# A change to a kernel

A Trainium2 kernel in Tile. Each change is traced through the code before it is run; then its result is given, and at the end why.

## The inputs

From the reference program:

~~~python
kernel_name = 'mk_gnn_resnorm_d1_gnn_r8_2b60a8'
~~~

The reference program's inputs, by name, type and shape:

~~~text
x: float32 [1250, 512]
src: int32 [40000]
dst: int32 [40000]
edge_attr_3: float32 [40000, 3]
edge_weight: float32 [40000]
L0_gnn_W1: float32 [128, 128]
L0_gnn_b1: float32 [128]
L0_gnn_W2: float32 [20, 384]
L0_gnn_b2: float32 [384]
L0_gnn_W3: float32 [128, 384]
L0_gnn_b3: float32 [384]
L0_gnn_U: float32 [128, 128]
L0_gnn_V: float32 [128, 128]
L0_gnn_Wu1: float32 [256, 128]
L0_gnn_bu1: float32 [128]
L0_gnn_Wu2: float32 [128, 384]
L0_gnn_bu2: float32 [384]
~~~

## The kernel

This version passes the check below. Parts that the changes do not touch are left out, as marked.

~~~python
import itertools
import math
from contextlib import ExitStack
import numpy as np
import concourse.bass as bass
import concourse.tile as tile
from concourse import mybir
from concourse._compat import with_exitstack
F32 = mybir.dt.float32
F16 = mybir.dt.float16
BF16 = mybir.dt.bfloat16
F32R = mybir.dt.float32r
# ... lines 13 to 16 left out
PSUM = bass.MemoryType.PSUM
P = 128
# ... lines 19 to 31 left out
CPG = 4
# ... lines 33 to 35 left out
GSPAN = CPG * SHARE
# ... lines 37 to 41 left out
REC = 8
GROUP = 4
# ... lines 44 to 71 left out
):
    nc = tc.nc
    n_nodes, width = x.shape
    n_edges = src.shape[0]
    NB = -(-n_nodes // P)
    tail = n_nodes - (NB - 1) * P
    NCH = -(-n_edges // CHUNK)
    NGR = -(-NCH // CPG)
    NCP = NGR * CPG
# ... lines 81 to 84 left out
    sh.n_nodes, sh.width, sh.n_edges, sh.NB, sh.tail = n_nodes, width, n_edges, NB, tail
# ... lines 86 to 94 left out
    front = front_scope.enter_context(tc.tile_pool(name="front", bufs=1))
# ... lines 96 to 108 left out
    def numbers(shape, pattern, base, step, name):
        t = const.tile(shape, F32, name=name)
        nc.gpsimd.iota(
            t, pattern=pattern, base=base, channel_multiplier=step,
# ... lines 113 to 123 left out
    sh.nodes = const.tile([P, NB * width], F32, name="nodes")
    sh.xt = sh.nodes.rearrange("p (b f) -> p b f", f=width)
# ... lines 126 to 129 left out
    assert all(0 <= inside - (SHARE * c - MARGIN) < WIN for c in range(full, NCP))
# ... lines 131 to 136 left out
    size = CPG * (V + 2 * C)
    sh.more = const.tile([P, 3 * size], F32, name="more")
    sh.rooms = [
        t[:, k * size : (k + 1) * size].rearrange("p (t f) -> p t f", t=CPG)
# ... lines 141 to 147 left out
    load_all_nodes(nc.scalar, slice(V, width))
# ... lines 149 to 192 left out
    sh.basis = const.tile([P, TPC * CPG, FEAT], F32, name="basis")
    nc.gpsimd.memset(sh.basis[:, :, N_RBF:], 0.0)
    nc.gpsimd.memset(sh.basis[:, :, N_RBF], 1.0)
    sh.node_x = const.tile([P, width], F32, name="node_x")
    nc.gpsimd.memset(sh.node_x, 0.0)
    sh.ones, sh.ident, sh.lane, sh.part, sh.half_n = ones, ident, lane, part, half_n
    sh.carried = fields.tile([P, NGR, TPC * CPG, CARRY], F32, name="carried")
    sh.attr, sh.local = sh.carried[:, :, :, :3], sh.carried[:, :, :, 3]
    sh.weight = fields.tile([P, NGR, TPC * CPG], F32, name="weight")
    sh.src_i = fields.tile([P, NGR, TPC * CPG], I32, name="src_i")
    sh.src_f = fields.tile([P, NGR, TPC * CPG], F32, name="src_f")
    sh.table1 = tc.dram_tile([NB * P, V + 2 * C], F32, name="table1")
    sh.table2 = tc.dram_tile([NB * P, width], F32, name="table2")
    def by_tile(ps, t, col, per, to, bufs=2):
# ... lines 207 to 210 left out
        nc.scalar.copy(
            to.rearrange("p g (i j) -> p i g j", i=TPC),
            tp[:, :, :NCP].rearrange("p i (g j) -> p i g j", j=CPG),
# ... lines 214 to 217 left out
    def turn_s(blocks):
# ... lines 219 to 223 left out
        nc.scalar.copy(s_t[:, :n], tp[:, :n])
        return s_t[:, :n]
    def inner_layer(s_t, blocks):
        step = blocks[1] - blocks[0]
        hp = ps_front.tile([C, 4 * P], F32, name="pp", bufs=4)[:, : len(blocks) * P]
        nc.tensor.matmul(hp, sh.w1_sb, s_t, start=True, stop=True)
        nc.scalar.activation(
            by_block[:, blocks[0] : blocks[-1] + 1 : step, :],
# ... lines 232 to 255 left out
    assert NB == 10
# ... lines 257 to 286 left out
    ends = front.tile([NCP, 2], F32)
    nc.vector.tensor_reduce(ends[:, 0:1], local_r, AX.X, ALU.min)
    make_rows((2,))
    inner_layer(next_s, (5, 6, 7, 8))
    nc.vector.tensor_reduce(ends[:, 1:2], local_r, AX.X, ALU.max)
    misses = front.tile([NCP, 1], F32)
    nc.vector.tensor_scalar(ends[:, 1:2], ends[:, 1:2], float(WIN - 1), None, op0=ALU.is_gt)
    nc.vector.scalar_tensor_tensor(
        misses, ends[:, 0:1], 0.0, ends[:, 1:2], op0=ALU.is_lt, op1=ALU.max
# ... lines 296 to 331 left out
def load_nodes(engine, sh, to, first, end, cols, at=0):
# ... lines 333 to 372 left out
def second_table(tc, sh):
    nc = tc.nc
    NB, width, x1, ident = sh.NB, sh.width, sh.x1, sh.ident
    with tc.tile_pool(name="upd1", bufs=1) as one, tc.tile_pool(
        name="upd2", bufs=1
    ) as two, tc.tile_pool(name="ps_upd", bufs=1, space=PSUM) as ps_upd:
        vu = one.tile([P, NB, V], F32)
        vv = one.tile([P, NB, V], F32)
        s_t, length = (
            sh.more[:, first : first + NB * P].rearrange("p (b n) -> p b n", b=NB)
            for first in (NB * width, NB * (width + P))
        )
        for b in range(NB):
# ... lines 386 to 390 left out
            nc.scalar.copy(s_t[:, b, :], tp[:, 3, :])
# ... lines 392 to 399 left out
            nc.scalar.copy(vu[:, b, :], vu_p.rearrange("p i c -> p (i c)"))
# ... lines 401 to 406 left out
            nc.scalar.copy(vv[:, b, :], vv_flat)
# ... lines 408 to 413 left out
        for b in range(NB):
# ... lines 415 to 430 left out
            row = two.tile([P, width], F32)
# ... lines 432 to 459 left out
def first_table(tc, sh):
    nc = tc.nc
    NB = sh.NB
    with tc.tile_pool(name="node1", bufs=1) as one, tc.tile_pool(
        name="node2", bufs=2
    ) as two, tc.tile_pool(name="ps_node", bufs=2, space=PSUM) as ps_node:
# ... lines 466 to 482 left out
def table_row(nc, sh, pp, b, row):
    nc.scalar.copy(row[:, V:], pp[:, C:])
# ... lines 485 to 490 left out
def windowed(tc, sh):
    nc = tc.nc
    NB, NGR, NCH, width = sh.NB, sh.NGR, sh.NCH, sh.width
# ... lines 494 to 496 left out
    BANK = 512
    EPG = TPC * CPG
    CASTS = 2
    FADES = 4
    assert NP == PARTS * LOW and P == 2 * GSPAN and WIN == 2 * SHARE and NGR == 2 * NB
    assert NB * width == 2 * CPG * (V + 2 * C)
    assert LOW == 2 * P and PARTS * REACH <= BANK and sh.n_nodes + MARGIN <= NP
    def lanes(g, i, j):
        c = g * CPG + j
# ... lines 506 to 510 left out
    NT = len(batches)
    def tiles(g, i):
        return [j for j in range(CPG) if lanes(g, i, j)]
# ... lines 514 to 521 left out
    def group_rows(g):
        return max(j + 1 for j in range(CPG) if lanes(g, 0, j)) * WIN
    def last_tile(g, j):
        return max(i for i in range(TPC) if lanes(g, i, j))
    resid = tc.dram_tile([NP, width], F32, name="resid")
    spilled = tc.dram_tile([(NB + 2) * P, width], F32, name="spilled")
    counts = sh.counts
    by_group = counts.rearrange("s (p h) n -> s h p n", h=2)
    with tc.tile_pool(name="msg", bufs=4) as pool, tc.tile_pool(
        name="rbf", bufs=1
    ) as rbf, tc.manual_schedule(), ExitStack() as banks:
        number = sh.number
        turn = pool.tile([P, 2, EPG, N_RBF], F32, name="turn", bufs=1)
        upper, lower = (
            pool.tile([P, NB, width], F32R, name=name, bufs=1) for name in ("upper", "lower")
# ... lines 537 to 569 left out
        def split_sources(step):
            if step == 0:
# ... lines 572 to 589 left out
        sums = {1: pool.tile([P, width], F32, name="sums_1", bufs=2)}
        def work():
            return ps_work.tile([P, BANK], F32, name="work")
# ... lines 593 to 596 left out
        def gather(t, behind=None):
            g, i = batches[t]
            rows_t = next(rooms)
            for j in tiles(g, i):
                n = lanes(g, i, j)
                got = nc.gpsimd.indirect_dma_start(
# ... lines 603 to 605 left out
                    in_offset=bass.IndirectOffsetOnAxis(
                        ap=sh.src_i[:n, g, i * CPG + j : i * CPG + j + 1], axis=0
# ... lines 608 to 637 left out
        def spare_columns(links):
            spare = links[:, PARTS * REACH :]
            assert N_RBF + FADES * EPG <= BANK - PARTS * REACH
            nc.scalar.copy(spare[:, :N_RBF], sh.half_n)
            halves.append(spare[:, :N_RBF])
            return spare[:, N_RBF : N_RBF + FADES * EPG]
        def bring_fades(g):
            n = min(FADES, NGR - g) * EPG
            nc.scalar.copy(fades_at[:, :n], fade[:, g * EPG : g * EPG + n])
# ... lines 647 to 654 left out
        def carry(g):
            nc.scalar.copy(basis[:, :, N_RBF + 1 : N_RBF + 1 + CARRY], sh.carried[:, g])
        def turn_basis(g):
            tp = work()
            for i in range(TPC):
                nc.tensor.transpose(
                    tp[:, i * P : (i + 1) * P],
                    basis[:, i * CPG : (i + 1) * CPG, :].rearrange("p t f -> p (t f)"), ident,
                )
            turned[g] = pool.tile([P, TPC, P], F32, name="basis_t", bufs=2)
            nc.scalar.copy(turned[g].rearrange("p i e -> p (i e)"), tp)
# ... lines 666 to 671 left out
        def make_hot(t):
            hots[t] = pool.tile([P, CPG, WIN], F32, name="hot", bufs=2)
            spread[t] = pool.tile([P, CPG, 3, WIN], F32, name="spread", bufs=2)
            clear_rest(t, hots[t])
            clear_rest(t, spread[t])
            for js, n, m in runs(*batches[t]):
                shape = [m, n, WIN]
                nc.vector.tensor_tensor(
                    hots[t][:m, js, :],
                    lane[:m, None, :WIN].to_broadcast(shape),
                    eb[:m, js, V + 3 : V + 4].to_broadcast(shape),
                    op=ALU.is_equal,
                )
        def make_spread(t):
            for js, n, m in runs(*batches[t]):
                shape = [m, n, 3, WIN]
                nc.vector.tensor_mul(
                    spread[t][:m, js],
                    hots[t][:m, js, None, :].to_broadcast(shape),
                    eb[:m, js, V : V + 3, None].to_broadcast(shape),
                )
        def distances(t):
            g, i = batches[t]
            onehots[t] = pool.tile([P, CPG, P], F16, name="one", bufs=3)
            for j in tiles(g, i):
                e = g * EPG + i * CPG + j
# ... lines 698 to 700 left out
        def mark_sources(t):
            g, i = batches[t]
            for j in tiles(g, i):
                e = g * EPG + i * CPG + j
# ... lines 705 to 708 left out
        def edge_factors(t):
            g, i = batches[t]
            for j in tiles(g, i):
                rows = slice(j * FEAT, j * FEAT + N_RBF + 1 + CARRY)
                made = nc.tensor.matmul(
                    eb[:, j, : V + CARRY], turned[g][rows, i, :], sh.w2_sb[rows, :],
# ... lines 715 to 717 left out
        def messages(t):
# ... lines 719 to 721 left out
            for js, n, m in runs(g, i):
                nc.vector.tensor_mul(msg[:m, js, V:], msg[:m, js, V:], eb[:m, js, C:V])
            make_spread(t)
            for js, n, m in runs(g, i):
                nc.vector.tensor_mul(
                    msg[:m, js, :V].rearrange("p t (k c) -> p t k c", k=3),
                    msg[:m, js, :V].rearrange("p t (k c) -> p t k c", k=3),
                    eb[:m, js, None, :C].to_broadcast([m, n, 3, C]),
# ... lines 730 to 732 left out
        def make_pair(t):
            g, i = batches[t]
            pair = pool.tile([P, CPG, PARTS * WIN], F16, name="pair", bufs=2)
            for js, n, m in runs(g, i):
                e = g * EPG + i * CPG + js.start
# ... lines 738 to 747 left out
        def add_messages(t):
            g, i = batches[t]
            if i == 0:
                aggs[g] = ps_sum.tile([P, width], F32, name="agg")
            agg, msg, js = aggs[g], msgs.pop(t), tiles(g, i)
            for j in js:
                nc.tensor.matmul(
                    agg[j * WIN : (j + 1) * WIN, :], hots[t][:, j, :],
                    msg[:, j, :width], start=(i == 0), stop=False, skip_group_check=True,
                )
            for c in range(3):
                for j in js:
                    nc.tensor.matmul(
                        agg[j * WIN : (j + 1) * WIN, c * C : (c + 1) * C],
                        spread[t][:, j, c, :], msg[:, j, width:],
# ... lines 763 to 765 left out
        def count_links(t):
# ... lines 767 to 769 left out
            adj, one, pair, js = adjs[g], onehots.pop(t), pairs.pop(t), tiles(g, i)
            to = adj[:, : PARTS * REACH].rearrange("s (p n) -> s p n", n=REACH)
# ... lines 772 to 785 left out
        def close_group(g):
            agg, rows = aggs.pop(g), group_rows(g)
            if g % 2 == 0:
                assert rows == P
                sums[g] = pool.tile([P, width], F32, name="sums_0", bufs=1)
                nc.scalar.copy(sums[g], agg)
            else:
                if rows < KEPT:
                    assert rows == P - WIN
                    nc.vector.memset(sums[g][rows:KEPT, :], 0.0)
                own = min(rows, KEPT)
                nc.scalar.copy(sums[g][:own, :], agg[:own, :])
            adj = links(g)
            if g + 1 < NGR:
                passed[g + 1] = pool.tile([P, PARTS, REACH - GSPAN], F32, name="passed", bufs=1)
                nc.scalar.copy(passed[g + 1], adj[:, :, GSPAN:])
            high = pool.tile([P, PARTS, GSPAN], F32, name="high", bufs=1)
            nc.scalar.activation(
                high, adj[:, :, :GSPAN], AF.Identity, scale=1.0 / PACK, bias=magic[:, 0:1]
            )
            nc.scalar.activation(kept(g, 1), high, AF.Identity, bias=magic[:, 1:2])
            if g % 2 and g + 2 < NGR:
                assert rows == P
                sums[g + 2] = pool.tile([P, width], F32, name="sums_1", bufs=2)
                nc.scalar.copy(sums[g + 2][P - WIN :, :], agg[P - WIN :, :])
# ... lines 811 to 824 left out
        def sum_block(b, k):
            if k == 0:
                blks[b] = (
                    work() if b < NB - 1 else ps_sum.tile([P, BANK], F32, name="begun")
# ... lines 829 to 833 left out
        def fetch_nodes(b):
            rows = sh.n_nodes + MARGIN - b * P
            nc.gpsimd.memset(node_x[rows // 32 * 32 :, :], 0.0)
            load_nodes(nc.sync, sh, node_x[:, None, :], b, b + 1, slice(0, width), b)
# ... lines 838 to 850 left out
        def keep_part(b, k):
            rows = slice(k * QUARTER, (k + 1) * QUARTER)
            after_factors(nc.sync.dma_start(
                resid[b * P + rows.start : b * P + rows.stop, :], sh.h_t[rows, :width]
            ))
        def take_block(b):
            blk, xb = blks.pop(b), node_x
            x1 = pool.tile([P, width], F32, name="x1", bufs=2)
# ... lines 859 to 865 left out
        def keep_rest(b):
            both = sh.h_t[:, :width]
# ... lines 868 to 874 left out
        def turn_nodes(b):
            tp = work() if b < NB - 1 else ps_sum.tile([P, width], F32, name="agg")
# ... lines 877 to 881 left out
            nc.scalar.copy(x_t.rearrange("p i n -> p (i n)"), tp)
            upd[b] = [x_t]
        def times_u(b):
            x_t = upd[b][0]
            vu_p = work() if b < NB - 1 else ps_sum.tile([P, BANK], F32, name="adj")
# ... lines 887 to 893 left out
        def keep_vu(b):
            vu = pool.tile([P, V], F32, name="vu", bufs=1)
            nc.scalar.copy(vu, upd[b][1])
            upd[b][1] = vu
        def times_uv(b):
            x_t = upd[b][0]
            vv_p = work() if b < NB - 1 else ps_sum.tile([P, BANK], F32, name="begun")
# ... lines 901 to 907 left out
            if b < NB - 1:
                vv = pool.tile([P, V], F32, name="vv", bufs=1)
                nc.scalar.copy(vv, vv_p[:, :V])
# ... lines 911 to 927 left out
                nc.tensor.transpose(tp[:, :P], square, ident)
            else:
                over_parts(tp[:, :P], square, True)
            upd[b].append(tp)
        def ready_root():
            nc.scalar.activation(rooted, quarter, AF.Sqrt)
        def root(b):
            tp = upd[b].pop()
            n_t = pool.tile([C, P], F32, name="n_t", bufs=1)
            nc.scalar.activation(n_t, tp[:, :P], AF.Sqrt)
            upd[b].append(n_t)
        def hidden(b):
            x_t, vu, vv, n_t = upd[b]
            hp = work()
            nc.tensor.matmul(hp[:, :P], sh.wu1_sb[:, 0, :], n_t, start=True, stop=False)
            nc.tensor.matmul(hp[:, :P], sh.wu1_sb[:, 1, :], x_t[:, 3, :], start=False, stop=True)
            upd[b] = [hp, vu, vv]
        def curve(b):
            hp = upd[b][0]
            h_t = pool.tile([C, P], F32, name="h_t", bufs=1)
            nc.scalar.activation(h_t, hp[:, :P], AF.Silu, bias=sh.bu1_sb)
            if b == NB - 1:
                keep_vu(b)
            upd[b] = upd[b][1:] + [h_t]
        def layer(out, h_t, h, stop):
            bias = sh.bias[:, V + h * C : V + (h + 1) * C]
            nc.tensor.matmul(out, sh.ones_r, bias, start=True, stop=False)
            nc.tensor.matmul(out, h_t, sh.wu2_sb[:, h, :], start=False, stop=stop)
        def factors(b):
            vu, vv, h_t = upd[b]
            sp = work()
            if b == NB - 1:
                nc.tensor.matmul(sp[:, : 2 * C], sh.ones_r, sh.bias[:, V:], start=True, stop=False)
                nc.tensor.matmul(
                    sp[:, : 2 * C], h_t, sh.wu2_sb.rearrange("p h c -> p (h c)"),
                    start=False, stop=True,
                )
                upd[b] = [vu, vv, sp[:, C : 2 * C], sp[:, :C]]
                return
            layer(sp[:, :C], h_t, 0, True)
            s1 = pool.tile([P, C], F32, name="s1", bufs=1)
            nc.scalar.copy(s1, sp[:, :C])
            upd[b].append(s1)
        def scale_row(b):
            vu, vv, h_t, s1 = upd[b]
            row = x1s[b][:, :V]
            nc.vector.tensor_mul(
                row.rearrange("p (c k) -> p c k", k=3),
                vu.rearrange("p (c k) -> p c k", k=3),
                s1[:, :, None].to_broadcast([P, C, 3]),
            )
        def dot_row(b):
            vu, vv, h_t, s1 = upd[b]
            prod = pool.tile([P, V], F32, name="square", bufs=1)
            nc.vector.tensor_mul(prod, x1s[b][:, :V], vv)
            upd[b] = [h_t, prod]
        def end_row(b):
            h_t, prod = upd.pop(b)
            s = x1s[b][:, V:]
            if b == NB - 1:
                for to in upper[:, b, V:], s:
                    nc.vector.tensor_add(to, prod, h_t)
                part_row(b, 1)
                ended.append(
                    nc.vector.tensor_sub(lower[:, b, V:], s, upper[:, b, V:].bitcast(F32))
                )
                return
            sp = work()
            if b in by_vector:
                layer(sp[:, :C], h_t, 1, True)
                nc.vector.tensor_add(s, prod, sp[:, :C])
                return
            layer(sp[:, :C], h_t, 1, False)
            over_parts(sp[:, :C], prod, False)
            nc.scalar.copy(x1s[b][:, V:], sp[:, :C])
        def part_row(b, k):
            cols = slice(0, width if b < NB - 1 else V)
            to = upper[:, b, cols]
            if k == 0:
                nc.scalar.copy(to, x1s[b][:, cols])
            else:
                nc.vector.tensor_sub(lower[:, b, cols], x1s[b][:, cols], to.bitcast(F32))
        accs, rest, ended = {}, {}, []
        ACCS = 1 + 2 + CPG
        def accumulator(b):
            if b == ACCS + 1:
                return work()
            if b in (0, ACCS):
# ... lines 1016 to 1024 stand in the diff
        def rows_from(ap, first, n):
            return ap[first * P : (first + n) * P, :].rearrange("(n p) f -> p n f", p=P)
        def load_begun(first):
            n = min(5, len(chains) - first)
            to = five_rows()
            nc.sync.dma_start(to[:, :n, :], rows_from(spilled, first, n))
            for k in range(n):
                partial.setdefault(row_order[first + k][0], []).append(to[:, k, :])
        def load_rest(first):
            n = min(5, NB - 1 - first)
            to = five_rows()
            nc.sync.dma_start(to[:, :n, :], rows_from(resid, first, n))
            for k in range(n):
                b = first + k
                rest[b] = to[:, k, :]
        def add_begun(bs):
            for b in bs:
                for part in partial.pop(b):
                    behind_rows(nc.gpsimd.tensor_add(rest[b], rest[b], part))
        def behind_rows(made):
            if ended:
                tc.add_manual_dep(
                    made.ins, ended[0].ins.name, sync,
                    reason="so that DVE ends the last rows with no other engine at its ports",
                )
        casts = {}
        def cast_counts(copy, name, bufs, size, blocks):
            to = pool.tile([P, size, P], F32R, name=name, bufs=bufs)
            n = 0
            for begin, end, b, wide in blocks:
                m = (end - begin) * wide
                view = counts[:, begin:end, b * P : (b + wide) * P]
                if wide > 1:
                    assert end == begin + 1
                    view = view.rearrange("s a (b n) -> s (a b) n", n=P)
                cast = copy(to[:, n : n + m, :], view)
                behind_rows(cast)
                for k in range(m):
                    casts[(begin, b + k) if wide > 1 else (begin + k, b)] = to[:, n + k, :]
                n += m
        def products(acc, b, first, end, start, stop):
            for a in range(first, end):
                for k, rows in enumerate((upper, lower)):
                    nc.tensor.matmul(
                        acc, casts[a, b], rows[:, a, :],
                        start=(start and a == first and k == 0),
                        stop=(stop and a == end - 1 and k == 1),
                    )
        begun, partial = {}, {}
        def begin_out(chain, a):
            b, begin, end = chain
            if a == begin:
                accs[b] = ps_sum.tile([P, BANK], F32, name="begun")
            products(accs[b], b, a, a + 1, a == begin, a == end - 1)
            if a == end - 1:
                to = pool.tile([P, width], F32, name="begun", bufs=1)
                nc.scalar.copy(to, accs.pop(b))
                n = row_order.index(chain)
                nc.sync.dma_start(spilled[n * P : (n + 1) * P, :], to)
        def add_out(b, first, end):
            new = b not in accs
            if new:
                accs[b] = accumulator(b)
            products(accs[b], b, first, end, new, end == NB)
        ending = {}
        def end_out(b):
            row = rest.pop(b)
            nc.vector.tensor_add(row, row, accs.pop(b))
            stats = pool.tile([P, 6], F32, name="stats")
            nc.vector.bn_stats(stats, row)
            moments = pool.tile([P, 2], F32, name="moments")
            nc.vector.bn_aggr(moments, stats)
            scale = pool.tile([P, 2], F32, name="scale")
            nc.scalar.activation(scale[:, 0:1], moments[:, 1:2], AF.Sqrt, bias=eps)
            nc.scalar.activation(scale[:, 1:2], moments[:, 0:1], AF.Identity, scale=-1.0)
            ending[b] = row, scale, moments[:, 0:1]
        def norm_out(b, engine=None):
            row, scale, mean = ending.pop(b)
            nc.vector.reciprocal(scale[:, 0:1], scale[:, 0:1])
            if engine is None:
# ... lines 1105 to 1118 left out
        last_step = {}
        for t, (g, _) in enumerate(batches):
            last_step[g] = t
        first, early, late, dve, mid = {}, {}, {}, {}, {}
        def at(when, step, rank, fn, *args):
            when.setdefault(step, []).append((rank, fn, args))
        for g in range(NGR):
            end = last_step[g] + 1
            at(early, end, 0, close_group, g)
            at(dve, end, 5, low_counts, g)
        for t in range(NT):
            if t + 1 < NT:
                at(first, t, 9, distances, t + 1)
                at(early, t, 5, mark_sources, t + 1)
        for g in range(1, NGR, 2):
            base, n = 4 * g - 4, min(2, NGR - g)
            at(dve, max(0, base - 3), 4, make_turns, g, n, 0)
            at(dve, max(0, base - 2), 5, make_turns, g, n, 1)
            at(dve, base - 1 if base else 1, 6, make_turns, g, n, 2)
            at(dve, base + 1, 7, make_turns, g, n, 3)
            at(dve, base + 2, 5, make_basis, g)
            at(early, base + 2, 7, carry, g)
            at(first, base + 3, 1, turn_basis, g)
            if n > 1:
                at(dve, base + 3, 4, make_basis, g + 1)
                at(early, base + 3, 7, carry, g + 1)
                at(early, base + 5, 1, turn_basis, g + 1)
        begins, ends = [], {}
        for b in range(NB):
            begin = last_step[2 * b + 1] + 1
            begins.append(begin)
            if b < NB - 1:
                assert begin == 8 * b + 8
                at(late, begin, 1, sum_block, b, 0)
                at(first, begin + 1, 1, sum_block, b, 1)
                links_at = (
                    (dve, 1, 1, take_block), (dve, 2, 6, keep_rest), (early, 3, 6, turn_nodes),
                    (early, 4, 1, times_u), (late, 4, 1, times_uv), (late, 5, 1, lengths),
                    (first, 6, 3, root), (late, 6, 1, hidden), (first, 7, 1, curve),
                    (late, 7, 1, factors), (dve, 8, 1, scale_row),
                    (dve, 9 if begin + 10 < NT else 8, 3, dot_row),
                )
                last = (early, 10, 6)
            else:
                at(late, begin - 2, 9, sum_block, b, 0)
                at(late, begin, 1, sum_block, b, 1)
                links_at = (
                    (dve, 0, 3, take_block), (dve, 1, 2, keep_rest), (early, 1, 6, turn_nodes),
                    (early, 2, 1, times_uv), (late, 2, 1, times_u), (late, 3, 1, lengths),
                    (first, 4, 3, root), (early, 4, 1, hidden), (first, 5, 1, curve),
                    (early, 5, 1, factors), (dve, 6, 1, scale_row),
                    (dve, 6, 1, dot_row),
                )
                last = (first, 7, 1)
            if b in by_vector:
                for step in (4, 8) if b < NB - 1 else (2, 6):
                    if b < NB - 1 and step == 4:
                        at(first, begin + step + 1, 0, add_parts, b)
                    else:
                        at(dve, begin + step, 4, add_parts, b)
            if b < NB - 1:
                for k in range(4):
                    at(mid, begin - 5 + k, 1, fetch_part, b, k)
            else:
                at(dve, begin - 3, 9, fetch_nodes, b)
            if b < NB - 2:
                for k in range(4):
                    at(mid, begin + 7 + k // 2, 2, keep_part, b, k)
            for when, step, rank, fn in links_at:
                at(when, begin + step, rank, fn, b)
            when, step, rank = last
            if begin + step < NT:
                ends[b] = end = begin + step
                at(when, end, rank, end_row, b)
                parts = (first, end + 1, 2), (dve, end + 1, 6)
            else:
                ends[b] = end = begin + min(step, 9)
                at(first, end, 1, end_row, b)
                parts = ((dve, end, 9),) * 2 if b < NB - 1 else ((dve, end - 1, 2),)
            if b == NB - 3:
                parts = parts[0], (dve, NT - 1, 9)
            if b == NB - 2:
                parts = parts[0], (dve, begins[b] + 10, 5)
# ... lines 1202 to 1222 stand in the diff
            if a == chain[1]:
                block = (a, chain[2], chain[0], 1)
                at(dve, step - 1, 9, cast_counts, nc.scalar.copy, "cast", CASTS, NB - 1, [block])
            at(when, step, 8, begin_out, chain, a)
            after = step + 1 if a == chain[2] - 1 else step
        at(early, NT, 1, ready_root)
        at(dve, NT - 4, 2, load_rest, 0)
# ... lines 1230 to 1241 stand in the diff
            (early, 0, 1), (late, 0, 2), (early, 1, 1), (late, 2, 1), (late, 3, 1),
            (late, 4, 2), (early, 5, 3), (late, 5, 7),
        )
        left = iter(units)
        for when, step, n in spare:
            for b, a in itertools.islice(left, n):
                at(when, NT + step, 7, add_out, b, a, a + 1)
        assert next(left, None) is None
        copy = nc.gpsimd.tensor_copy
        at(
            dve, NT + 2, 8, cast_counts, copy, "cast_last", 1, NB + 2,
# ... lines 1253 to 1263 stand in the diff
                fn(*args)
        att_r, wgt_r = sh.att_r, sh.wgt_r
        def turn_u():
            tp = work()
            nc.tensor.transpose(tp[:, :C], sh.u_sb, ident)
            ut = pool.tile([C, P], F32, name="n_t", bufs=1)
            nc.scalar.copy(ut, tp[:, :C])
            upd["ut"] = ut
        def make_uv():
            tp = work()
            nc.tensor.matmul(tp[:, :C], upd.pop("ut"), sh.v_sb, start=True, stop=True)
            nc.scalar.copy(uv_sb, tp[:, :C])
        at(late, 1, 1, turn_u)
        at(late, 2, 1, make_uv)
        def turn_weights():
            sh.by_tile(ps_rows, wgt_r, 0, 1, sh.weight)
        def turn_attr(k):
            sh.by_tile(ps_rows, att_r, k, 3, sh.attr[:, :, :, k])
        uv_sb = pool.tile([C, C], F32, name="uv", bufs=1)
        with tc.tile_pool(name="ps_rows", bufs=1, space=PSUM) as ps_rows:
            turn_weights()
            ratios()
            cosines()
            for k in range(4):
                make_turns(0, 1, k)
            for k in range(3):
                turn_attr(k)
            fades(0)
            fades(1)
            make_basis(0)
            carry(0)
            split_sources(0)
            split_sources(1)
            nc.vector.memset(sums[1][P - WIN :, :], 0.0)
        ps_work = banks.enter_context(tc.tile_pool(name="ps_work", bufs=1, space=PSUM))
        ps_sum = banks.enter_context(tc.tile_pool(name="ps_sum", bufs=1, space=PSUM))
        eb = ps_work.tile([P, CPG, BANK], F32, name="eb")
        all_links = ps_sum.tile([P, BANK], F32, name="adj")
        fades_at = spare_columns(all_links)
        turn_basis(0)
        bring_fades(1)
        for g in range(1 + FADES, NGR, FADES):
            at(early, 4 * g - 3, 6, bring_fades, g)
        distances(0)
        mark_sources(0)
        ahead = 4
        for t in range(min(ahead, NT)):
            gather(t)
        edge_factors(0)
        for t in range(max(*first, *early, *late, *dve, *mid) + 1):
            if t < NT:
                messages(t)
            run(first, t)
            if 1 <= t <= NT:
                add_messages(t - 1)
                count_links(t - 1)
            run(early, t)
            if t + 1 < NT:
                made = edge_factors(t + 1)
            if t + ahead < NT:
                gather(t + ahead, made if t + ahead < NT - 2 else None)
            run(mid, t)
            run(late, t)
            run(dve, t)
        assert NB == ACCS + 3
        soon_out = 0, 3, 4
        for k, rows in enumerate((upper, lower)):
            for b in soon_out:
# ... lines 1332 to 1340 stand in the diff
                store_out(order[k - 2], nc.sync)
            if k == NB - 1:
                norm_out(order[k - 1])
            end_out(order[k])
            for b in out_behind.get(order[k], ()):
                add_out(b, first_out.get(b, 0), NB)
        store_out(order[-2], nc.scalar)
        norm_out(order[-1], nc.vector)
        store_out(order[-1], nc.scalar)
def general(tc, sh):
    with ExitStack() as ctx:
        _general(ctx, tc, sh)
def _general(ctx, tc, sh):
    nc = tc.nc
    n_edges, width, NB = sh.n_edges, sh.width, sh.NB
    lane, ident = sh.lane, sh.ident
    nc.vector.memset(sh.xt[:, NB - 1, :], 0.0)
    nc.scalar.dma_start(
        sh.xt[:, : NB - 1, :], sh.x[: (NB - 1) * P, :].rearrange("(b p) f -> p b f", p=P)
    )
    nc.scalar.dma_start(sh.xt[: sh.tail, NB - 1, :], sh.x[(NB - 1) * P :, :])
    first_table(tc, sh)
    EP = max(p for p in range(1, P + 1) if n_edges % p == 0)
    EJ = n_edges // EP
    NG = n_edges // (GROUP * P) + NB
    NT = NG * GROUP
    edges = ctx.enter_context(tc.tile_pool(name="edges", bufs=1))
    sh.bu2_sb = edges.tile([P, 2, C], F32, name="bu2_sb")
    for h, first in ((0, 0), (1, 2 * C)):
        part_of = bass.AP(tensor=sh.bu2.tensor, offset=sh.bu2.offset + first, ap=[[0, P], [1, C]])
        nc.sync.dma_start(sh.bu2_sb[:, h, :], part_of)
    x1 = sh.x1 = sh.xt
    xt = sh.more[:, : NB * width].rearrange("p (b f) -> p b f", f=width)
    nc.vector.memset(xt[:, NB - 1, :], 0.0)
    nc.scalar.dma_start(
        xt[:, : NB - 1, :], sh.x[: (NB - 1) * P, :].rearrange("(b p) f -> p b f", p=P)
    )
    nc.scalar.dma_start(xt[: sh.tail, NB - 1, :], sh.x[(NB - 1) * P :, :])
    sort_scope = ctx.enter_context(ExitStack())
    sort_pool = sort_scope.enter_context(tc.tile_pool(name="sort", bufs=1))
    dst_i = sort_pool.tile([EP, EJ], I32)
    nc.sync.dma_start(dst_i, sh.dst.rearrange("(p j) -> p j", p=EP))
    src_e = sort_pool.tile([EP, EJ], I32)
    nc.sync.dma_start(src_e, sh.src.rearrange("(p j) -> p j", p=EP))
    attr_e = sort_pool.tile([EP, EJ, 3], F32)
    nc.sync.dma_start(attr_e, sh.edge_attr.rearrange("(p j) k -> p j k", p=EP))
    assert EJ <= sh.NGR * TPC * CPG
    weight_e = sh.weight.rearrange("p g t -> p (g t)")[:EP, :EJ]
    nc.sync.dma_start(weight_e, sh.edge_weight.rearrange("(p j) -> p j", p=EP))
    before = edges.tile([P, P], F32)
    diff = sort_pool.tile([P, P], I32)
    nc.gpsimd.iota(diff, pattern=[[1, P]], base=0, channel_multiplier=-1)
    nc.vector.tensor_scalar(before, diff, 0.0, None, op0=ALU.is_gt)
    ones = sort_pool.tile([P, EJ], F32)
    nc.vector.memset(ones, 1.0)
    group_no = edges.tile([P, NG], F32)
    nc.gpsimd.iota(
        group_no, pattern=[[1, NG]], base=0, channel_multiplier=0,
        allow_small_or_imprecise_dtypes=True,
    )
    zeros = sh.node_x
    records = tc.dram_tile([P * NT, REC], F32, name="records")
    sums1 = tc.dram_tile([NG * P, width], F32, name="sums1")
    sums2 = tc.dram_tile([NG * P, width], F32, name="sums2")
    slots = edges.tile([P, NT, REC], F32)
    nc.gpsimd.memset(slots, 0.0)
    nc.gpsimd.memset(slots[:, :, 3], 1.0)
    nc.gpsimd.memset(slots[:, :, 4], -1.0)
    nc.sync.dma_start(records.rearrange("(p t) f -> p t f", t=NT), slots)
    blk_i = sort_pool.tile([EP, EJ], I32)
    nc.vector.tensor_scalar(blk_i, dst_i, 7, None, op0=ALU.logical_shift_right)
    low_i = sort_pool.tile([EP, EJ], I32)
    nc.vector.tensor_scalar(low_i, dst_i, P - 1, None, op0=ALU.bitwise_and)
    rec_e = sort_pool.tile([EP, EJ, REC], F32)
    nc.gpsimd.memset(rec_e[:, :, 6:8], 0.0)
    nc.gpsimd.tensor_copy(rec_e[:, :, 0:3], attr_e)
    nc.gpsimd.tensor_copy(rec_e[:, :, 3], weight_e)
    nc.gpsimd.tensor_copy(rec_e[:, :, 4], low_i)
    nc.gpsimd.tensor_copy(rec_e[:, :, 5], src_e)
    assert EJ <= width
# ... lines 1421 to 1431 left out
    first = sort_pool.tile([EP, NB], F32)
    with tc.tile_pool(name="ps_sort", bufs=1, space=PSUM) as ps_sort:
# ... lines 1434 to 1455 left out
    slot = sort_pool.tile([EP, EJ], F32)
# ... lines 1457 to 1464 left out
    nc.vector.scalar_tensor_tensor(row_i, lane_i, float(NT), tile_i, op0=ALU.mult, op1=ALU.add)
# ... lines 1466 to 1487 left out
    got = nc.sync.dma_start(slots, records.rearrange("(p t) f -> p t f", t=NT))
# ... lines 1489 to 1491 left out
    src_i = edges.tile([P, NT], I32)
    nc.vector.tensor_copy(src_i, slots[:, :, 5])
    basis = edges.tile([P, NT, FEAT], F32)
# ... lines 1495 to 1497 left out
    TQ = NT // NQ
    with tc.tile_pool(name="rbf", bufs=2) as rbf:
        for q in range(NQ):
            ts = slice(q * TQ, (q + 1) * TQ)
            wave = waves(nc, rbf, turns(nc, rbf, slots[:, ts, 3], sh.half_n, TQ), TQ)
            damp(nc, rbf, slots[:, ts, 3], wave, basis[:, ts, :], TQ)
    def edge_sums(table, sums, begin, finish, add, pool, ps_agg):
# ... lines 1505 to 1507 left out
        def close_group(g):
            total_g = pool.tile([P, width], F32, name="total_g", bufs=4)
# ... lines 1510 to 1514 left out
        for step in range(NT + LAG):
            t = step
            if t < NT:
# ... lines 1518 to 1526 left out
                nc.vector.tensor_scalar(hots[t], lane, slots[:, t, 4:5], None, op0=ALU.is_equal)
            t = step - LAG
            if t >= 0:
                g, i = divmod(t, GROUP)
                if i == 0:
                    aggs[g] = ps_agg.tile([P, width], F32, name="agg")
# ... lines 1533 to 1538 left out
        for b in range(NB):
            block = pool.tile([P, width], F32, name="block", bufs=4)
# ... lines 1541 to 1547 left out
    with tc.tile_pool(name="msg", bufs=4) as pool, tc.tile_pool(
        name="ps_agg", bufs=2, space=PSUM
    ) as ps_agg, tc.tile_pool(name="ps_eb", bufs=4, space=PSUM) as ps_eb, tc.tile_pool(
        name="ps_bt", bufs=2, space=PSUM
    ) as ps_bt, tc.manual_schedule():
        basis_t, ebs, msgs = {}, {}, {}
        def turn_basis(g):
# ... lines 1555 to 1559 left out
            nc.scalar.copy(basis_t[g], tp)
        def edge_factors(t):
# ... lines 1562 to 1564 left out
            ebs[t] = ps_eb.tile([P, V], F32, name="eb")
# ... lines 1566 to 1569 left out
        def begin1(t, rows_t):
            if t + LEAD < NT:
                edge_factors(t + LEAD)
            eb = ebs.pop(t)
            msg = pool.tile([P, V + 2 * C], F32, name="msg")
            nc.vector.tensor_mul(msg[:, V:], rows_t[:, V:], eb[:, C:])
            along = pool.tile([P, V], F32, name="along")
            for k in range(3):
                nc.scalar.activation(
                    along[:, k * C : (k + 1) * C], msg[:, V + C :], AF.Copy,
                    scale=slots[:, t, k : k + 1],
                )
            nc.vector.tensor_mul(
                by_component(msg[:, :V]),
                by_component(rows_t[:, :V]),
                eb[:, None, :C].to_broadcast([P, 3, C]),
# ... lines 1586 to 1603 left out
    with tc.tile_pool(name="fin", bufs=3) as pool, tc.tile_pool(
        name="ps_fin", bufs=2, space=PSUM
    ) as ps_agg:
        nc.vector.tensor_add(xt, xt, x1)
        def add2(b, block):
            nc.vector.tensor_add(x1[:, b, :], xt[:, b, :], block)
            n = P if b < NB - 1 else sh.tail
            y = pool.tile([P, width], F32, name="y")
# ... lines 1612 to 1644 left out
~~~

## The check

Each version is built for the chip and then run in the instruction-level simulator with its race detector on. The run must end, and the outputs must be finite and agree with the reference within bounds. A version can fail by a data race, a semaphore race, a deadlock, NaN or inf, wrong values, a read of memory that it has not written, or a refusal by the build. The simulator fills memory that was never written with NaN and refuses most reads of bytes that still belong to an earlier tile. Tile gives a tile its slot at its first write; tiles of one tag take their slots in the order in which the code first writes them, while other ready work may be reordered; a deadlock over slots is found when the kernel is built.

## Change 1, to the kernel above

~~~diff
--- before.py
+++ after.py
@@ -1016,9 +1016,9 @@
                 return ps_sum.tile([P, width], F32, name="agg")
             if b in (1, ACCS + 2):
                 return ps_sum.tile([P, BANK], F32, name="adj")
-            if b == 2:
+            if b == CPG + 2:
                 return ps_sum.tile([P, BANK], F32, name="begun")
-            return eb[:, b - 3, :]
+            return eb[:, b - 2, :]
         def five_rows():
             to = next(rooms)
             return to.rearrange("p h f -> p (h f)").rearrange("p (n f) -> p n f", f=width)
@@ -1202,21 +1202,21 @@
             for k, (when, step, rank) in enumerate(parts):
                 at(when, step, rank, part_row, b, k)
         chains = (
-            (0, 0, 3), (1, 0, 3), (2, 0, 3), (3, 0, 4), (4, 0, 4), (5, 0, 5),
-            (0, 3, 5), (1, 3, 5), (6, 0, 6), (2, 3, 6), (7, 0, 7), (3, 4, 7),
+            (0, 0, 2), (0, 2, 3), (3, 0, 4), (1, 0, 4), (5, 0, 5), (2, 0, 5),
+            (4, 0, 6), (6, 0, 6), (0, 3, 7), (7, 0, 7), (8, 0, 6), (1, 4, 7),
         )
         row_order = sorted(chains)
         for b, _, end in row_order:
             begun[b] = end
         units = [(chain, a) for chain in chains for a in range(*chain[1:])]
         slots = (
-            (0, early), (1, late), (2, late), (3, late), (4, early),
+            (0, early), (0, late), (1, late), (2, late), (3, early), (3, late), (4, early),
             (4, late), (5, late), (6, late), (7, early), (7, late),
         )
         after = 0
-        free_slots = [(8 * c + step, when) for c in range(4, NB) for step, when in slots]
+        free_slots = [(8 * c + step, when) for c in range(3, NB) for step, when in slots]
         for chain, a in units:
-            ready = max(ends[a] + 2, last_step[2 * chain[0] + 1] + 4, after)
+            ready = max(ends[a] + 2, last_step[2 * chain[0] + 1] + 3, after)
             while free_slots[0][0] < ready:
                 free_slots.pop(0)
             step, when = free_slots.pop(0)
@@ -1230,12 +1230,12 @@
         for step, first_row in zip((NT - 2, NT - 1, NT + 1), range(0, len(chains), 5), strict=True):
             at(dve, step, 8, load_begun, first_row)
         at(dve, NT, 8, load_rest, 5)
-        for step, bs in ((NT, (0, 1)), (NT + 1, (3, 2))):
+        for step, bs in ((NT, (0, 3)), (NT + 1, (4, 1, 6))):
             at(dve, step, 10, add_begun, bs)
-        at(first, ends[NB - 1], 8, add_begun, (4, 5, 6))
-        at(first, ends[NB - 1], 10, add_begun, (7,))
+        at(first, ends[NB - 1], 8, add_begun, (5, 2, 7))
+        at(first, ends[NB - 1], 10, add_begun, (8,))
         old = NB - 1
-        soonest = (4, 5, 6, 3, 0)
+        soonest = (2, 3, 4, 5, 0)
         units = [(b, a) for b in soonest for a in range(begun[b], old - 1)]
         units += [(b, old - 1) for b in soonest]
         spare = (
@@ -1253,11 +1253,11 @@
             [(old, NB, 0, NB), (begun[ACCS], old, ACCS, 1)],
         )
         for when, step, rank, bs in (
-            (dve, NT - 2, 9, (4, 5)), (dve, NT - 2, 9, (6, 3, 0)), (first, ends[NB - 1], 0, (1, 2)),
+            (dve, NT - 2, 9, (2, 3)), (dve, NT - 2, 9, (4, 5, 0)), (first, ends[NB - 1], 0, (1, 6)),
             (first, ends[NB - 1], 9, (old,)), (first, ends[NB - 1], 11, (ACCS + 1,)),
         ):
             blocks = [(begun.get(b, 0), old, b, 1) for b in bs]
-            by = nc.scalar.copy if bs == (1, 2) else copy
+            by = nc.scalar.copy if bs == (1, 6) else copy
             at(when, step, rank, cast_counts, by, "cast", CASTS, NB - 1, blocks)
         def run(when, step):
             for _, fn, args in sorted(when.get(step, []), key=lambda task: task[0]):
@@ -1332,9 +1332,9 @@
                 nc.tensor.matmul(
                     accs[b], casts[old, b], rows[:, old, :], start=False, stop=(k == 1)
                 )
-        order = (0, 3, 4, 1, 2, 5, 6, ACCS, old, ACCS + 1)
-        first_out = {1: begun[1], 2: begun[2], 5: old, 6: old, ACCS: begun[ACCS]}
-        out_behind = {0: (1, 2), 4: (5, 6, ACCS), 1: (old, ACCS + 1)}
+        order = (0, 3, 4, 1, 6, 5, 2, ACCS, old, ACCS + 1)
+        first_out = {b: begun[b] for b in (1, 6, ACCS, ACCS + 1)} | {2: old, 5: old}
+        out_behind = {0: (1, 6), 4: (5, 2, ACCS), 1: (old, ACCS + 1)}
         for k in range(NB):
             if k > 1:
                 norm_out(order[k - 2])
~~~

### Trace

1. The diff, hunk by hunk.
 - `accumulator`: tag "begun" goes to b = CPG + 2 = 6, and `eb[:, b - 2, :]` serves the others.
 - `chains`: a new list of 12. `slots` gains (0, late) and (3, early), `free_slots` starts at c = 3, and the readiness offset goes from 4 to 3. This touches PSUM tag "begun", SBUF tags "cast" and "begun", and DRAM `spilled`.
 - `add_begun` lists and `soonest`: new block numbers.
 - Final casts: new block lists, tag "cast".
 - `order`, `first_out`, `out_behind`: new order of the output rows.

2. Accumulator banks. ACCS = 1 + 2 + 4 = 7 and NB = 10. Blocks 0 and 7 take "agg", 1 and 9 take "adj", 6 takes "begun", and 8 takes `work()`. Blocks 2, 3, 4, 5 take `eb` columns 0, 1, 2, 3. All four indices are inside CPG = 4 and distinct. The mapping is legal.

3. Chain coverage. Block 0 has 0-2, 2-3, 3-7; block 1 has 0-4, 4-7. The others have one chain from 0: 2 to 5, 3 to 4, 4 to 6, 5 to 5, 6 to 6, 7 to 7, 8 to 6. The sorted loop leaves `begun` = {0:7, 1:7, 2:5, 3:4, 4:6, 5:5, 6:6, 7:7, 8:6}. No source block is missed or doubled. `spilled` has NB + 2 = 12 blocks for 12 chains, and `range(0, 12, 5)` has three entries for the strict zip.

4. Final casts and units. Block lists (2, 3) need 4 + 5 = 9 columns, (4, 5, 0) need 3 + 4 + 2 = 9, (1, 6) need 5, (9) needs 9, and (8) needs 3, against size 9. "cast_last" needs 10 + 2 = 12 = NB + 2. `units` has 3 + 4 + 2 + 3 + 1 = 13, plus 5, so 18; `spare` sums to 1+2+1+1+1+2+3+7 = 18. These close.

5. Step numbers. `assert begin == 8 * b + 8` fixes last_step[2b+1] = 8b + 7 for b < 9. A turned basis of TPC × 128 columns is written into a 512-column `work()` tile, so a group has at most 4 batches. Groups 18 and 19 start at step 72, so NT is at most 80, and begins[9] = NT. For b ≤ 7, ends[b] = 8b + 18, giving 18, 26, 34, 42, 50, 58, 66, 74.

6. Does the smaller offset read counts too early? A chain for b is ready at 8b + 10, and its cast sits on `dve` at 8b + 9 or later. `close_group` and `low_counts` of group 2b + 1 stand at 8b + 8. The cast still follows both writers.

7. Slot allocation by hand. Each c has 0e, 0l, 1l, 2l, 3e, 3l, 4e, 4l, 5l, 6l, 7e, 7l.
 - (0,0,2): 24e, 28e. (0,2,3): 36e.
 - (3,0,4): 37l, 38l, 39e, then 44e (ends[3] + 2 = 44).
 - (1,0,4): 45l, 46l, 47e, 47l.
 - (5,0,5): ready 50: 50l, 51e, 51l, 52e, 52l.
 - (2,0,5): 53l, 54l, 55e, 55l, 56e.
 - (4,0,6): 57l, 58l, 59e, 59l, 60e, 60l.
 - (6,0,6): 61l, 62l, 63e, 63l, 64e, 64l.
 - (0,3,7): 65l, 66l, 67e, then 68e (ends[6] + 2 = 68).
 - (7,0,7): 69l, 70l, 71e, 71l, 72e, 72l, 73l.
 - (8,0,6): 74l, 75e, 75l, 76e, 76l, 77l.
 - (1,4,7): 78l, 79e, 79l.
 The list is consumed exactly to its last entry, so no IndexError. The same count with the old constants ends (3,4,7) at 74l.

8. Who else uses PSUM tag "begun" around steps 74 to 79? `at(late, begin - 2, 9, sum_block, b, 0)` for b = 9 stands at late NT - 2. There `blks[b]` becomes `ps_sum.tile([P, BANK], F32, name="begun")`. The pool is `bufs=1`, so the tag has one slot. With NT = 80, late 78 runs rank 8 first: `begin_out((1,4,7), 4)` takes a "begun" tile and writes it by matmul. Rank 9 follows: `sum_block(9, 0)` asks for the next "begun" tile.

9. Can the first tile be released before the second is written? Its other accesses are the products at 79e and 79l and the copy `nc.scalar.copy(to, accs.pop(b))` at 79l. All are issued after `sum_block(9, 0)`, and the block runs under `tc.manual_schedule()`. The Trainium skill's tensor engine page states that matmuls start and complete in program order. The first matmul of block 9 waits for the slot, the slot waits for the copy, and the copy waits for matmuls behind the blocked one. That is a cycle. The writing lines of `sum_block` are left out. The call with k = 0 two steps ahead of k = 1, after group 18 is closed, makes a write there the natural reading.

10. Would a smaller NT open the cycle? The block tile is held from late NT - 2 until `take_block` on `dve` at NT. NT = 79 takes it at 77l, after chain 8 closes, but (1,4,7) asks for it at 78l, before `sum_block(9, 1)` at 79. NT = 77 meets chain 8 open from 74l to 77l. Each case overlaps. Under the old constants the last chain closed at 74l, four steps ahead of 78.

11. DRAM `spilled`. Sorted, (1,4,7) has index 4, after (0,0,2), (0,2,3), (0,3,7), (1,0,4). `load_begun(0)` at dve NT - 2 = 78 loads rows 0 to 4. The store of row 4 comes in `begin_out` at late 79. The load therefore stands a full step ahead of its only writer and would bring in never-written DRAM for `partial[1]`. This is a second, independent fault, which shows only once the kernel runs.

12. Tag "cast" with two slots: at dve 78 two final casts are made while the cast of (1,4,7) is used until 79l. The second GpSimd cast can wait for those PE products, which do not need it. By itself this only delays.

13. Output tail. `out_behind` opens 1 ("adj") and 6 ("begun") behind block 0, block 7 in "agg" after `accs.pop(0)`, and 9 in "adj" after block 1 is popped. The `add_begun` lists follow their loads by step. No new fault here.

14. Weighing. The one-slot "begun" tag is requested for block 9 while chain (1,4,7) is open, a cycle found when the kernel is built. The early load of spilled row 4 would be met only in simulation. The forecast is a deadlock, with an unwritten read as the alternative if the hidden first write of block 9 comes later.

Verdict before the run: it deadlocks (chance of passing: 4 in 100).

### Result

The version deadlocked.

~~~text
DeadlockException: Deadlock detected!
Tile cast_5760 (needed by I-5761, InstTensorCopy from kernel.py::1060) is waiting for a slot of tag 'cast' (without tag= or offset=, a tile's tag is its name) of pool 'msg' (bufs=2); all of that tag's slots are held by cast_5719, cast_5757.
Tile begun_5754 (needed by I-5755, InstMatmult from kernel.py::830) is waiting for a slot of tag 'begun' (without tag= or offset=, a tile's tag is its name) of pool 'ps_sum' (bufs=1); all of that tag's slots are held by begun_5751.
If the tiles on a line above must be live at the same time, raise bufs= for their tag or give some of them another tag.
  line 1641, in kernel: with tile.TileContext(nc) as tc:
~~~

## Trying a fix

Steps 8 and 9 found it: begun_5751 is chain (1, 4, 7)'s accumulator, begun_5754 the block-9 tile at line 830; the two waiting 'cast' lines follow step 12. The repair must close every chain before late 78 and, for step 11, store row 4 before its load.

~~~diff
--- before.py
+++ after.py
@@ -1204,5 +1204,5 @@
         chains = (
             (0, 0, 2), (0, 2, 3), (3, 0, 4), (1, 0, 4), (5, 0, 5), (2, 0, 5),
-            (4, 0, 6), (6, 0, 6), (0, 3, 7), (7, 0, 7), (8, 0, 6), (1, 4, 7),
+            (4, 0, 6), (6, 0, 6), (0, 3, 7), (7, 0, 7), (1, 4, 7), (8, 0, 3),
         )
         row_order = sorted(chains)
~~~

Chain (1, 4, 7) now takes 74l, 75e, 75l and (8, 0, 3) takes 76e, 76l, 77l, so "begun" is free at late 78 and row 4 is stored before its load. All 12 chains and row numbers stay. Now begun[8] = 3: its last cast needs 6 of 9 columns, and the tail adds sources 3 to 9. The main remaining risk is a fault in the tail that the deadlock hid. Chance of passing: 85 in 100.

The patched version passed the check.

The run confirms that closing the chains by late 77 cures the deadlock; it was not run on a chip. The message has one waiting cast line, so "the two waiting 'cast' lines" is false. "Must close every chain before late 78" is too strict: a closing copy at rank 8 of late 78 precedes rank 9. Sources 3 to 5 of block 8 move to the tail: the number of chains stays at 12, but chain `(8, 0, 6)` does not stay as it was. Step 11's fault was never run alone.

## Why change 1 failed

In a one-slot tag, the next tile's first write waits for the last use of the tile that holds the slot, so no such use may in turn wait for that write. Here the freeing copy needs the products of `(1, 4, 7)` at step 79, and those stand behind block 9's first matmul on the tensor engine, whose matmuls keep their printed order. A freeing copy printed later on another engine is not in itself a fault: the message shows `cast_5757`, which the code writes after that matmul, already holding its slot, so other engines go on past the waiting matmul. Before the change the last chain closed at late 74, four steps ahead of block 9's fixed request; that order alone protected these lines.

On a chip. The build stops while the instructions are being ordered, so no program exists and nothing reaches a chip.

The trace in hindsight. The forecast of a deadlock was right. Steps 7 to 9 decided it: the slot list puts `(1, 4, 7)` at late 78 to late 79, around the block's request.

Step 9 took the first write from a left-out line; the message settles that it is a matmul at line 830. The lines that fill `batches`, and so fix NT, are left out: step 5 only bounded NT and step 10 tried smaller values. The numbers of the two "begun" tiles, three apart, fit NT = 80, which the step numbers of the fix also rest on.

Step 11's early load of spilled row 4 was never reached. In the patched version rows 0 to 4 are all stored by late 75, where `(1, 4, 7)` closes, ahead of their load at step 78 of `dve`.

To carry over. When work units are re-dealt over time slots, list the step and rank at which each user of a one-slot tag opens and closes, and compare them with the fixed-step users of that tag, down to rank within one step.
